# A change to a kernel

A Trainium2 kernel in raw Bass. Each change is traced through the code before it is run; then its result is given, and at the end why.

## The kernel

This version passes the check below. Parts that the changes do not touch are left out, as marked.

~~~python
from contextlib import ExitStack
import concourse.bass as bass
from concourse import mybir
F32 = mybir.dt.float32
F32R = mybir.dt.float32r
BF16 = mybir.dt.bfloat16
F16 = mybir.dt.float16
U32 = mybir.dt.uint32
I32 = mybir.dt.int32
ALU = mybir.AluOpType
ACT = mybir.ActivationFunctionType
AX = mybir.AxisListType
# ... lines 13 to 19 left out
def moe_attention_layer(nc, x, wq_t, wk_t, wv_t, wo_t, bq, bk, bv, bo, gate_t, beta,
                        gate_w, up_w, down_w, sh_gate, sh_up, sh_down, out):
    B, S, D = x.shape
# ... lines 23 to 26 left out
    T = S // P
# ... lines 28 to 37 left out
    NPAIR = (2 * B * S // HALF - E) // 2
    NSOLO = (2 * B * S + E * (HALF - 1)) // HALF - 2 * NPAIR
    NRUN = NPAIR + NSOLO
    NBARE = 2 * NBLK - 2 * NPAIR - NSOLO
# ... lines 42 to 50 left out
    with ctx:
# ... lines 52 to 55 left out
        psum = ctx.enter_context(nc.psum_tensor("psum", [P, 8, 512], F32))
        plain_arena = sb("plain_arena", [P, PLAIN_WORDS], F32)
        split_arena = sb("split_arena", [P, SPLIT_WORDS], F32R)
        def layout(arena, words):
            at = [0]
            def take(*shape):
# ... lines 62 to 64 left out
                assert at[0] + n <= words, (at[0] + n, words)
                view = arena[:, at[0]:at[0] + n]
                at[0] += n
# ... lines 68 to 73 left out
        before = sb("before", [P, P], BF16)
# ... lines 75 to 97 left out
        def after(eng, semaphore, value):
            if not (isinstance(value, int) and value <= 0):
                eng.wait_ge(semaphore, value)
# ... lines 101 to 144 left out
        both = plain_take(T, 2, E)
# ... lines 146 to 157 left out
        earlier = plain_take(E)
# ... lines 159 to 210 left out
        p_xhi = sem("p_xt_hi")
        p_xlo = sem("p_xt_lo")
# ... lines 213 to 226 left out
        p_ch = sem("p_columns_marked")
        p_ca = sem("p_columns_apart")
        MARKED = 5
        p_om = sem("p_order_summed")
        p_or = sem("p_order_read")
# ... lines 232 to 243 left out
        LN, RT, RUN_STEPS = 9, 24, 8
# ... lines 245 to 252 left out
        def at(t, r, q, k):
            b = t + k
            if isinstance(b, int) and not 0 <= b < B:
                return None, None, None
            return b, (r + k) % ROW_SLOTS, q + (r + k) // ROW_SLOTS
# ... lines 258 to 267 left out
        def p_sync(sp):
# ... lines 269 to 275 left out
            load(1, 1)
            sp.dma_start(wvg_raw[:, :, 0:D], wv_t.rearrange("(k p) n -> p k n", p=P)).then_inc(s_wvg, 16)
            sp.dma_start(wvg_raw[:, :, D:L], gate_t.rearrange("(k p) e -> p k e", p=P)).then_inc(s_wvg, 16)
            for n, (b, to) in enumerate(((bq, bqk[:, 0, :]), (bk, bqk[:, 1, :]), (bv, bv_col[:, :]))):
                sp.dma_start(to, b.rearrange("(k p) -> p k", p=P), allow_slow_non_contiguous=True
                             ).then_inc(s_small, 16)
            sp.dma_start(beta_sb[:, :], beta.partition_broadcast(P)).then_inc(s_small, 16)
            load(2, 2)
            load(3, 3)
            sp.dma_start(wo_raw[:, :, :], wo_t.rearrange("(k p) n -> p k n", p=P)).then_inc(s_wo, 16)
            sp.dma_start(bo_sb[:, :], bo.partition_broadcast(P)).then_inc(s_wo, 16)
            def turn(t, r, q):
                b, u, n = at(t, r, q, 4)
                if b is not None and t >= 0:
                    sp.wait_ge(p_xnr, t + 1)
                    load(b, u)
                b, u, n = at(t, r, q, -2)
                if b is not None and b < B - 1:
                    store_qk(sp, b, u % 2)
                b, u, n = at(t, r, q, 0)
                if b is not None:
                    v = u % 2
                    sp.wait_ge(p_vb, T * b + T)
                    sp.dma_start(v_d[ds(b, 1), :, :, :].rearrange("o p a c -> p (o a c)"),
                                 p_v[:, v, :, :].rearrange("p a c -> p (a c)")).then_inc(p_vst[v], 16)
            over_turns(turn)
        def p_gpsimd(pool):
            pool.memset(eps[:, :], EPS).then_inc(s_const, 1)
            pool.memset(ident[:, :], 0.0).then_inc(s_pz, 1)
            pool.wait_ge(s_pz, 1)
            pool.affine_select(out=ident[:, :], in_=ident[:, :], compare_op=ALU.not_equal, fill=1.0,
                               base=0, pattern=[[-1, P]], channel_multiplier=1).then_inc(s_const, 1)
            pool.memset(order_f[:, :], 0.0).then_inc(s_oz, 1)
            pool.iota(steps_i[:, 0:E], [[1, E]], base=0, channel_multiplier=0).then_inc(s_iota, 1)
            pool.iota(steps_i[:, E:2 * E], [[0, E]], base=0, channel_multiplier=1).then_inc(s_iota, 1)
            pool.iota(steps_i[:, 2 * E:2 * E + NC], [[1, NC]], base=0, channel_multiplier=0).then_inc(s_iota, 1)
            pool.memset(before[:, :], 1.0).then_inc(s_pz, 1)
            pool.memset(mask[:, :], 0.0).then_inc(s_pz, 1)
            pool.memset(ones[:, :], 1.0).then_inc(s_const, 1)
            pool.wait_ge(s_pz, 3)
            pool.affine_select(out=before[:, :], in_=before[:, :], compare_op=ALU.is_gt, fill=0.0,
                               base=0, pattern=[[1, P]], channel_multiplier=-1).then_inc(s_const, 1)
            pool.affine_select(out=mask[:, 0:P], in_=mask[:, 0:P], compare_op=ALU.is_ge,
                               fill=MASKED / SCALE, base=0, pattern=[[1, P]],
                               channel_multiplier=-1).then_inc(s_const, 1)
            pool.affine_select(out=mask[:, P:2 * P], in_=mask[:, P:2 * P], compare_op=ALU.is_ge,
                               fill=MASKED / SCALE, base=0, pattern=[[-1, P]],
                               channel_multiplier=1).then_inc(s_const, 1)
            pool.wait_ge(s_steps, 1)
            ROUND = 12582912.0
            def chain(b):
                k = [0]
                def then(ins):
                    k[0] += 1
                    ins.then_inc(p_ps, 1)
                    pool.wait_ge(p_ps, 6 * b + k[0])
                return then
            for b in range(B):
                v = b % 2
                flat = slot[:, b * T:(b + 1) * T, :].rearrange("p t k -> p (t k)")
                pool.wait_ge(p_at, b + 1)
                if b >= 2:
                    pool.wait_ge(p_om, b + 1)
                    pool.wait_ge(p_ch, (2 * T - MARKED) * (b - 1))
                then = chain(b)
                then(pool.tensor_copy(slot_at[:, :], flat))
                then(pool.tensor_scalar(slot_pc[:, 1, :], slot_at[:, :], 1.0 / P, 0.5 * (1 - P) / P, ALU.mult, ALU.add))
                then(pool.tensor_scalar(slot_pc[:, 1, :], slot_pc[:, 1, :], ROUND, None, ALU.add))
                then(pool.tensor_scalar(col_at[:, v, :], slot_pc[:, 1, :], -ROUND, None, ALU.add))
                then(pool.tensor_scalar(slot_pc[:, 0, :], col_at[:, v, :], -float(P), None, ALU.mult))
                then(pool.tensor_tensor(slot_pc[:, 0, :], slot_pc[:, 0, :], slot_at[:, :], ALU.add))
                for n in range(2 * T):
                    last = pool.tensor_scalar(in_row[:, v, n, :], steps_f[:, 0:P], slot_pc[:, 0, n:n + 1], None, ALU.is_equal)
                    if n < MARKED and b < B - 1:
                        a = b % FOUR * T + n // 2
                        pool.tensor_scalar(in_col[:, v, n, :], steps_f[:, :], col_at[:, v, n:n + 1],
                                           within[:, a:a + 1], ALU.is_equal, ALU.mult)
                last.then_inc(p_oh, 1)
        def p_tensor(pe):
            def turn_rows(b, v):
# ... lines 356 to 362 stand in the diff
                                            p_xn[:, v, a, c * P:(c + 1) * P], ident[:, :])
                last.then_inc(p_tr, 1)
            def queries_or_keys(b, v, k, chunks=range(KD)):
                for m in chunks:
                    pe.wait_ge(p_lo, 4 * b + 2 * k + m + 1)
# ... lines 368 to 376 stand in the diff
                        (lambda part, c=c: p_xt[:, v, part, c, a * P:(a + 1) * P],
                         lambda part, c=c: wvg[:, part, c, :]) for c in range(KD)]).then_inc(p_vm, 1)
            def prefix(b):
                pe.wait_ge(p_mb, b + 1)
                pe.wait_ge(p_xlo, min(b + 3, B) if isinstance(b, int) else b + 3)
                pe.matmul(psum[:, 0, 0:T * E], before[:, :], member[:, :, :].rearrange("p a e -> p (a e)"),
                          start=True, stop=False, skip_group_check=True)
                for a in range(T):
                    last = pe.matmul(
                        psum[:, 0, (a + 1) * E:(T + 1) * E].rearrange("p (n e) -> p n e", e=E), ones[:, :],
                        member[:, a:a + 1, :].to_broadcast([P, T - a, E]), start=False, stop=(a == T - 1),
                        skip_group_check=True)
                last.then_inc(p_pre, 1)
            def tokens_to_slots(b, v):
                pe.wait_ge(p_oh, b + 1)
                pe.wait_ge(p_ch, (2 * T - MARKED) * (b + 1))
                if b == B - 1:
                    pe.wait_ge(p_lastc, 1)
                pe.wait_ge(p_or, b + 1)
                for n in range(2 * T):
                    last = pe.matmul(psum[:, 1, 0:NC], in_row[:, v, n, :], in_col[:, v, n, :],
                                     start=(n == 0), stop=(n == 2 * T - 1))
                last.then_inc(p_om, 1)
            def rank_blocks():
                pe.wait_ge(p_hu, 1)
                pe.matmul(psum[:, 0, 64:66], before[:, :], halves_used[:, :], start=True, stop=True)
                pe.matmul(psum[:, 0, 66:68], ones[:, :], halves_used[:, :], start=True, stop=True).then_inc(p_rk, 1)
            def list_runs():
                pe.wait_ge(p_rs, RUN_STEPS)
                for n, (first, second) in enumerate(((own_f, own_f), (unit_id[:, 0:1], unit_id[:, 1:2]))):
                    at = 128 + 64 * n
                    pe.matmul(psum[0:1, 0, at:at + NLIST], first[0:NBLK, :], in_list[0:NBLK, 0:NLIST],
                              start=True, stop=False, skip_group_check=True)
                    last = pe.matmul(psum[0:1, 0, at + NPAIR:at + NLIST], second[0:NBLK, :], in_list[0:NBLK, NLIST:],
                                     start=False, stop=True, skip_group_check=True)
                last.then_inc(p_rl, 1)
            def turn(t, r, q):
                old_b, old_u, _ = at(t, r, q, -2)
# ... lines 415 to 422 stand in the diff
                    turn_rows(next_b, next_u % 2)
                elif done_b is not None and b is None:
                    prefix(done_b)
                if t == B + 1:
                    list_runs()
                    queries_or_keys(old_b, old_u, 1, (0,))
                    tokens_to_slots(old_b, old_u % 2)
                    queries_or_keys(old_b, old_u, 1, (1,))
                    return
                if old_b is not None:
                    queries_or_keys(old_b, old_u, 1)
# ... lines 434 to 443 stand in the diff
            over_turns(turn)
            pe.wait_ge(p_vb, T * B)
            for m in range(KD):
                for c in range(KD):
                    last = pe.matmul(psum[:, 6, m * B:(m + 1) * B], wvg_raw[:, c, m * P:(m + 1) * P], xsum[:, c, :],
                                     start=(c == 0), stop=(c == KD - 1))
            last.then_inc(p_vs, 1)
        def p_scalar(act):
            def root(g):
                w = len(GROUPS[g]) * T
                act.wait_ge(p_ln, LN * g + 3)
                act.activation(part[:, 9, 0:w], part[:, 4, 0:w], ACT.Sqrt, bias=eps[:, 0:1]).then_inc(p_root, 1)
            def normalise(b, u, n):
                v = u % 2
                g, k = GROUP_OF[b]
                act.wait_ge(p_ln, LN * g + LN)
                after(act, p_xst[v], 16 * pairs(u, n))
                after(act, p_tr, b - 1)
                for a in range(T):
                    last = act.activation(p_xn[:, v, a, :], p_x[:, u, a, :], ACT.Identity,
                                          bias=shifted[:, g % 2, k * T + a:k * T + a + 1],
                                          scale=rstd[:, g % 2, k * T + a:k * T + a + 1])
                last.then_inc(p_xnr, 1)
                act.wait_ge(p_xnr, b + 1)
                act.dma_start(xn_d[ds(b * S, S), :].rearrange("(a p) d -> p a d", p=P),
                              p_xn[:, v, :, :]).then_inc(p_xst[v], 16)
            def rows_hi(b, u):
                act.wait_ge(p_tr, b + 1)
                for c in range(KD):
                    act.activation(p_xt[:, u, 0, c, :], psum[:, c, :], ACT.Identity,
                                   accum_out=xsum[:, c, ds(b, 1)]).then_inc(p_xhi, 1)
            def proj_hi(b, u, n, k):
                v = u % 2
                if k == 0:
                    after(act, p_qst[v], 64 * pairs(u, n))
                for m in range(KD):
                    act.wait_ge(p_mm, 4 * b + 2 * k + m + 1)
                    act.activation(p_qk[:, v, k, 0, m, :], psum[:, 2 + 2 * k + m, :], ACT.Identity,
                                   bias=bqk[:, k, m:m + 1]).then_inc(p_hi, 1)
            def mark_column(b, u, n):
                done, a = (2 * T - MARKED) * b + n - MARKED, b % FOUR * T + n // 2
                act.wait_ge(p_ps, 6 * b + 4)
                after(act, p_ch, done if b == B - 1 and n == MARKED else done - 1)
                act.activation(apart[:, n % 2, :], steps_f[:, :], ACT.Abs, bias=col_at[:, u % 2, n:n + 1], scale=-1.0
                               ).then_inc(p_ca, 1)
                act.wait_ge(p_ca, done + 1)
                after(act, p_om, b + 1)
                act.activation(in_col[:, u % 2, n, :], apart[:, n % 2, :], ACT.Relu, bias=within[:, a:a + 1],
                               scale=within_neg[:, a:a + 1]).then_inc(p_ch, 1)
            def values_out(b, u, n, tiles):
                v = u % 2
                if tiles[0] == 0:
                    after(act, p_vst[v], 16 * pairs(u, n))
                    after(act, p_at, b - 1)
                for a in tiles:
                    act.wait_ge(p_vm, T * b + a + 1)
                    act.copy(p_v[:, v, a, :], psum[:, 6 + a % 2, 0:L]).then_inc(p_vb, 1)
            def turn(t, r, q):
                now, later, next_, old = (at(t, r, q, k) for k in (0, 2, 1, -2))
                if t == B + 1:
                    for n in range(MARKED, 2 * T):
                        mark_column(old[0], old[1], n)
                if old[0] is not None:
                    if isinstance(t, int) and t == 2:
                        act.wait_ge(s_small, 64)
                    proj_hi(*old, 0)
                if begins_group(t) is not None:
                    root(begins_group(t))
                if next_[0] is not None:
                    rows_hi(next_[0], next_[1])
                if old[0] is not None:
                    proj_hi(*old, 1)
                for a in range(T):
                    if now[0] is not None:
                        values_out(*now, (a,))
                    if old[0] is not None and t < B + 1 and a > 0 and MARKED + a - 1 < 2 * T:
                        mark_column(old[0], old[1], MARKED + a - 1)
                if later[0] is not None:
                    normalise(*later)
                if isinstance(t, int) and t == -2:
                    act.wait_ge(s_wqk, 32)
                    for n in range(2):
                        act.copy(wqk[:, 0, n, :, :].rearrange("p k n -> p (k n)"), wqk_raw[:, n, :]).then_inc(s_whi, 1)
                    act.wait_ge(s_wvg, 32)
                    act.copy(wvg[:, 0, :, :], wvg_raw[:, :, :]).then_inc(s_whi, 1)
            act.wait_ge(s_const, 1)
            over_turns(turn)
        def p_vector(dve):
            def chain(semaphore, total, b):
                k = [0]
                def then(ins):
                    k[0] += 1
                    assert k[0] <= total
                    ins.then_inc(semaphore, 1)
                    dve.wait_ge(semaphore, total * b + k[0])
                return then, k
            def statistics(b, u, n):
                g, k = GROUP_OF[b]
                dve.wait_ge(s_x[u], 16 * n + 16)
                for a in range(T):
                    last = dve.bn_stats(stats[:, g % 2, k * T + a, :], p_x[:, u, a, :])
                last.then_inc(p_bn, 1)
            def variance(g):
                w = len(GROUPS[g]) * T
                then, _ = chain(p_ln, LN, g)
                dve.wait_ge(p_bn, GROUPS[g][-1] + 1)
                m0, q0, m1, q1 = (stats[:, g % 2, 0:w, c] for c in (1, 2, 4, 5))
                dve.tensor_tensor(part[:, 0, 0:w], m0, m1, ALU.add)
                dve.tensor_tensor(part[:, 1, 0:w], m0, m1, ALU.subtract)
                then(dve.tensor_tensor(part[:, 2, 0:w], q0, q1, ALU.add))
                dve.tensor_scalar(mean[:, 0:w], part[:, 0, 0:w], 0.5, None, ALU.mult)
                then(dve.scalar_tensor_tensor(out=part[:, 3, 0:w], in0=part[:, 1, 0:w], scalar=0.25,
                                              in1=part[:, 1, 0:w], op0=ALU.mult, op1=ALU.mult))
                then(dve.scalar_tensor_tensor(out=part[:, 4, 0:w], in0=part[:, 2, 0:w], scalar=1.0 / D,
                                              in1=part[:, 3, 0:w], op0=ALU.mult, op1=ALU.add))
            def inverse_root(g):
                w, s = len(GROUPS[g]) * T, g % 2
                then, k = chain(p_ln, LN, g)
                k[0] = 3
                raw = part[:, 5, 0:w]
                dve.wait_ge(p_root, g + 1)
                then(dve.reciprocal(raw, part[:, 9, 0:w]))
                then(dve.scalar_tensor_tensor(out=part[:, 6, 0:w], in0=part[:, 4, 0:w], scalar=EPS,
                                              in1=raw, op0=ALU.add, op1=ALU.mult))
                then(dve.tensor_tensor(part[:, 7, 0:w], part[:, 6, 0:w], raw, ALU.mult))
                then(dve.tensor_scalar(part[:, 8, 0:w], part[:, 7, 0:w], -0.5, 1.5, ALU.mult, ALU.add))
# ... lines 570 to 628 left out
            def rows_lo(b, u):
# ... lines 630 to 633 left out
                last.then_inc(p_xlo, 1)
# ... lines 635 to 641 left out
            def token_places(b):
                g = b // FOUR
                here = order_f[:, :] if g == 0 else order_g[:, g - 1, :]
                dve.wait_ge(p_om, b + 3)
                dve.wait_ge(p_or, b + 1)
                if g > 0 and b % FOUR == 0:
                    dve.tensor_copy(here, psum[:, 1, 0:NC]).then_inc(p_or, 1)
                else:
                    dve.tensor_tensor(here, psum[:, 1, 0:NC], here, ALU.add).then_inc(p_or, 1)
                if g > 0 and b % FOUR == FOUR - 1:
                    dve.wait_ge(p_or, b + 2)
                    dve.tensor_scalar(order_t[:, :], here, 1.0, float(FOUR * S * g), ALU.min, ALU.mult)
                    dve.tensor_tensor(order_f[:, :], order_f[:, :], here, ALU.add).then_inc(p_os, 1)
                    dve.wait_ge(p_os, 2 * g - 1)
                    dve.tensor_tensor(order_f[:, :], order_f[:, :], order_t[:, :], ALU.add).then_inc(p_os, 1)
# ... lines 657 to 665 left out
            def first_state():
                then, _ = chain(p_first, 10, 0)
# ... lines 668 to 675 left out
                then(dve.tensor_scalar(fill[:, :], start[:, :], 0.0, -float(BLK), ALU.mult, ALU.add))
                then(dve.tensor_scalar(carry[:, :], start[:, :], 0.0, float(E), ALU.is_equal, ALU.mult))
                then(dve.tensor_scalar(turn_of[:, :], start[:, :], float(E - 1), -float(E), ALU.is_equal, ALU.mult))
                then(dve.tensor_scalar(turn_of[:, :], turn_of[:, :], 1.0, None, ALU.add))
                then(dve.tensor_scalar(within[:, :], steps_f[:, 0:FOUR * T], float(P), 1.0, ALU.mult, ALU.add))
                then(dve.tensor_scalar(within[:, :], within[:, :], column[:, 0:1], None, ALU.add))
                dve.tensor_scalar(within_neg[:, :], within[:, :], -1.0, None, ALU.mult)
                dve.tensor_scalar(block_end[:, :], column[:, :], 1.0, float(BLK), ALU.add, ALU.mult)
                dve.tensor_scalar(steps_one[:, :], steps_f[:, 0:NPAIR], 1.0, None, ALU.add)
                for h in range(2):
                    last = dve.tensor_scalar(unit_id[:, h:h + 1], column[:, :], 2.0, float(h), ALU.mult, ALU.add)
                last.then_inc(s_steps, 1)
            def block_use():
                then, k = chain(p_oc, 6, 0)
                flat = own_cmp[:, :, :].rearrange("p b e -> p (b e)")
                dve.tensor_scalar(flat, passed[:, :, :].rearrange("p b e -> p (b e)"), column[:, 0:1], None, ALU.is_le)
                then(dve.scalar_tensor_tensor(out=short[:, :], in0=behind[:, :], scalar=block_end[:, 0:1],
                                              in1=fill[:, :], op0=ALU.is_equal, op1=ALU.mult))
                then(dve.tensor_reduce(rows_used[:, 0:1], short[:, :], AX.X, ALU.add))
                then(dve.tensor_scalar(rows_used[:, 1:2], passed[:, B, E - 1:E], column[:, 0:1], None, ALU.is_gt))
                then(dve.scalar_tensor_tensor(out=rows_used[:, 2:3], in0=rows_used[:, 0:1], scalar=float(BLK),
                                              in1=rows_used[:, 1:2], op0=ALU.add, op1=ALU.mult))
                dve.tensor_scalar(halves_used[:, 0:1], rows_used[:, 2:3], float(HALF), None, ALU.is_gt)
                dve.tensor_scalar(halves_used[:, 1:2], rows_used[:, 2:3], 0.0, None, ALU.is_gt).then_inc(p_hu, 1)
                then(dve.tensor_tensor(own_cmp[:, :, :], own_cmp[:, :, :],
                                       turn_of[:, :].unsqueeze(1).to_broadcast([P, B + 1, E]), ALU.mult))
                then(dve.tensor_reduce(own_f[:, :], flat, AX.X, ALU.add))
                assert k[0] == 6
            def run_places():
                then, k = chain(p_rs, RUN_STEPS, 0)
                pairs_before, used_before = ranks[:, 0:1], ranks[:, 1:2]
                paired = pair_at[:, 0:1]
                dve.wait_ge(p_hu, 1)
                dve.wait_ge(p_rk, 1)
                dve.tensor_scalar(unused[:, :], halves_used[:, :], 0.0, None, ALU.is_equal)
                then(dve.tensor_copy(ranks[:, :], psum[:, 0, 64:68]))
                dve.tensor_scalar(solo_at[:, 0:1], pairs_before, float(NPAIR), -2.0, ALU.min, ALU.mult)
                dve.tensor_tensor(solo_at[:, 1:2], pairs_before, used_before, ALU.add)
                dve.scalar_tensor_tensor(out=bare_at[:, 0:1], in0=ranks[:, 2:3], scalar=-2.0 * NPAIR,
                                         in1=ranks[:, 3:4], op0=ALU.add, op1=ALU.add)
                then(dve.scalar_tensor_tensor(out=paired, in0=pairs_before, scalar=float(NPAIR),
                                              in1=halves_used[:, 0:1], op0=ALU.is_lt, op1=ALU.mult))
                dve.tensor_tensor(solo_at[:, 2:3], solo_at[:, 0:1], solo_at[:, 1:2], ALU.add)
                dve.tensor_tensor(bare_at[:, 1:2], unit_id[:, 1:2], solo_at[:, 1:2], ALU.subtract)
                for h in range(2):
                    dve.scalar_tensor_tensor(out=picked[:, h:h + 1], in0=paired, scalar=0.0,
                                             in1=halves_used[:, 1 - h:2 - h], op0=ALU.is_equal, op1=ALU.mult)
                then(dve.scalar_tensor_tensor(out=pair_at[:, 1:2], in0=pairs_before, scalar=1.0, in1=paired,
                                              op0=ALU.add, op1=ALU.mult))
                then(dve.tensor_tensor(bare_at[:, 2:3], bare_at[:, 1:2], bare_at[:, 0:1], ALU.add))
                for h in range(2):
                    dve.scalar_tensor_tensor(out=place_of[:, 0, h:h + 1], in0=solo_at[:, 2:3], scalar=float(h + 1),
                                             in1=picked[:, h:h + 1], op0=ALU.add, op1=ALU.mult)
                then(dve.tensor_tensor(bare_at[:, 3:4], bare_at[:, 2:3], unused[:, 1:2], ALU.add))
                for h in range(2):
                    last = dve.tensor_tensor(place_of[:, 1, h:h + 1], bare_at[:, 2 + h:3 + h], unused[:, 1 - h:2 - h],
                                             ALU.mult)
                then(last)
                then(dve.tensor_tensor(listed_at[:, :], place_of[:, 0, :], place_of[:, 1, :], ALU.add))
                dve.tensor_scalar(in_list[:, 0:NPAIR], steps_one[:, :], pair_at[:, 1:2], None, ALU.is_equal)
                for h in range(2):
                    at = NPAIR + h * (NSOLO + NBARE)
                    last = dve.tensor_scalar(in_list[:, at:at + NSOLO + NBARE], steps_one[:, 0:NSOLO + NBARE],
                                             listed_at[:, h:h + 1], None, ALU.is_equal)
                then(last)
                assert k[0] == RUN_STEPS
            def last_columns():
                v = (B - 1) % 2
                dve.wait_ge(p_ps, 6 * (B - 1) + 4)
                for n in range(MARKED):
                    a = (B - 1) % FOUR * T + n // 2
                    last = dve.tensor_scalar(in_col[:, v, n, :], steps_f[:, :], col_at[:, v, n:n + 1],
                                             within[:, a:a + 1], ALU.is_equal, ALU.mult)
                last.then_inc(p_lastc, 1)
            def order_known():
                dve.wait_ge(p_os, 2 * (B // FOUR - 1))
                dve.tensor_scalar(order[:, :], order_f[:, :], -1.0, 0.0, ALU.add, ALU.max).then_inc(p_ord, 1)
            def run_list():
                dve.wait_ge(p_rl, 1)
                dve.tensor_copy(sched[0:1, :, :], psum[0:1, 0, 128:256].rearrange("p (n w) -> p n w", n=2)[:, :, 0:NLIST]
# ... lines 756 to 761 stand in the diff
                    statistics(*ahead)
                if begins_group(t) is not None:
                    variance(begins_group(t))
                if done[0] is not None:
                    choose(done[0], done[1])
                if begins_group(t) is not None:
                    inverse_root(begins_group(t))
                if isinstance(t, int) and t == -2:
                    first_state()
                    split_weights()
                if next_[0] is not None:
                    rows_lo(next_[0], next_[1])
                if isinstance(t, int) and t == B:
                    allot(done[0])
                if t == B + 1:
                    run_places()
                    last_columns()
                    run_list()
                    proj_lo(old[0], old[1], 0)
                    token_places(old[0])
                    order_known()
                    proj_lo(old[0], old[1], 1)
                    return
                if old[0] is not None:
                    proj_lo(old[0], old[1], 0)
                    proj_lo(old[0], old[1], 1)
                if done[0] is not None and not (isinstance(t, int) and t == B):
# ... lines 789 to 796 stand in the diff
        split_take = layout(split_arena, SPLIT_WORDS)
        split_take(2, KD, D)
        c_w = split_take(2, 2, 3, 1024)
        c_xt = split_take(2, 2, KD, S)
        c_h = split_take(2, 2, MC, S)
        b_k = split_take(G, 2, S)
        plain_take = layout(plain_arena, PLAIN_WORDS)
        c_x = plain_take(T, D)
        c_sg = plain_take(2, S)
        c_y = plain_take(2, T, D)
        c_hf = plain_take(2, S)
        c_zeros = plain_take(D)
        plain_take(3840 - D)
        c_raw = plain_take(3, 1024)
        RUNS = ((True, 0), (False, 0), (True, 1), (True, 2), (False, 1), (True, 3))
        ROUNDS = NPAIR // 4
        assert NPAIR % 4 == 0 and NSOLO == 2 * ROUNDS + 1
        b_raw = plain_take(3, 1024)
        b_w = c_w[:, 1, :, :, :]
        b_q = c_h[:, 1, :, :, :].rearrange("p a m s -> p (a m s)").rearrange("p (g c s) -> p g c s", g=G, c=2)
        b_ldw = sem("b_shared_loaded")
        b_whi = sem("b_shared_hi")
        b_wlo = sem("b_shared_lo")
        b_kz = sem("b_k_zeroed")
        b_nz = sem("b_maxima_zeroed")
        c_ldw = [sem(f"c_raw_loaded{n}") for n in range(3)]
        c_ldx = sem("c_rows_gathered")
        c_tr = sem("c_transposed")
        c_xhi = sem("c_xt_hi")
        c_xlo = sem("c_xt_lo")
        c_whi = sem("c_w_hi")
        c_wlo = sem("c_gate_up_w_lo")
        c_dlo = sem("c_down_w_lo")
        c_ix = sem("c_run_rows_staged")
        c_zero = sem("c_zero_rows_ready")
        c_bare = sem("c_unused_rows_zeroed")
        c_gu = sem("c_gate_up")
        c_silu = sem("c_silu")
        c_mul = sem("c_hidden")
        c_hhi = sem("c_hidden_hi")
        c_hlo = sem("c_hidden_lo")
        c_dn = sem("c_down")
        c_yc = sem("c_y_copied")
        c_st = [sem(f"c_y_stored{u}") for u in range(2)]
        def gate_up(pe, m, out, w, xt):
            for n in range(2):
                last = split_products(pe, out(m, n), [
                    (lambda part, c=c: w(part, n, c * M + m * P, P), lambda part, c=c: xt(part, c))
                    for c in range(KD)])
            return last
        def down(pe, m, tiles, h, w):
            for a in range(tiles):
                for k, (p, q) in enumerate(PASSES):
                    last = pe.matmul(psum[:, 6 + a // 2, (a % 2) * D:(a % 2 + 1) * D],
                                     h(p, m, a), w(q, 2, m * D, D),
                                     start=(m == 0 and k == 0 and a % 2 == 0), stop=(m == MC - 1 and k == 2),
                                     skip_group_check=True)
            return last
        def is_last(i):
            return isinstance(i, int) and i == ROUNDS
        def product(m, n, wide):
            if wide:
                return psum[:, 2 * (m % 2) + n, :]
            return psum[:, m, n * HALF:(n + 1) * HALF]
        def run(i, k):
            if k == len(RUNS):
                i, k = i + 1, 0
            if is_last(i):
                return len(RUNS) * ROUNDS, False, NPAIR, TILES[-1] * ROUNDS
            wide, at = RUNS[k]
            place = 4 * i + at if wide else NPAIR + 1 + 2 * i + at
            return len(RUNS) * i + k, wide, place, TILES[-1] * i + TILES[k]
        TILES = [0]
        for wide, _ in RUNS:
            TILES.append(TILES[-1] + (T if wide else T // 2))
        def over_runs(eng, body):
            with eng.Fori(0, ROUNDS - 1) as i:
                for k in range(len(RUNS)):
                    body(i, k)
            for k in range(len(RUNS)):
# ... lines 877 to 907 left out
        def load_qk(sp, b, g):
            hold_after(sp, b_t, 32 * b + 8 * g + 8 - 32)
            for par in range(2):
                at = 64 * par
                for k, (dram, tile) in enumerate(((q_d, b_q), (k_d, b_k))):
                    rows = dram[ds(b, 1), g * 64:(g + 1) * 64, :, :].rearrange(
                        "o (p q d) w s -> q (o d) w p s", q=2, d=DH)[par]
                    sp.dma_start(tile[at:at + 16, g, :, :].bitcast(F32), rows[:, k, :, :]).then_inc(b_ldqk[g], 16)
                    sp.dma_start(tile[at + 16:at + 48, g, :, :].bitcast(F32), rows.rearrange("d w p s -> (d w) p s")
                                 ).then_inc(b_ldqk[g], 16)
        def c_sync(sp):
# ... lines 919 to 946 left out
            def body(i, k):
# ... lines 948 to 956 left out
                n, _, _, _ = run(i, k)
                _, _, place, _ = run(i, k + 1)
# ... lines 959 to 964 left out
        def c_gpsimd(pool):
            def gather(i, k):
                n, wide, place, _ = run(i, k)
                v, tiles = k % 2, (T if wide else T // 2)
                unit = pool.value_load(sched[0:1, 1, ds(place, 1)], min_val=0, max_val=2 * NBLK - (2 if wide else 1))
                pool.tensor_copy(run_ix[:, v, 0:tiles], order[:, ds(2 * unit, tiles)]).then_inc(c_ix, 1)
                hold(pool, c_ix, n + 1)
                for a in range(tiles):
# ... lines 973 to 975 left out
            def down_lo(i, k):
                n, _, _, _ = run(i, k)
# ... lines 978 to 996 left out
            def body(i, k):
                if is_last(i):
                    return
                n, wide, _, _ = run(i, k)
# ... lines 1001 to 1009 left out
        def c_tensor(pe):
            def turn(wide):
                tiles = T if wide else T // 2
                for c in range(KD):
                    for a in range(tiles):
# ... lines 1015 to 1019 left out
            def body(i, k):
                n, wide, _, _ = run(i, k)
                u, tiles = k % 2, (T if wide else T // 2)
                cols = tiles * P
                w = lambda part, n, at, cols: c_w[:, u, part, n, at:at + cols]
                pe.wait_ge(c_xlo, n + 1)
                pe.wait_ge(c_wlo, 2 * n + 2)
                for m in range(MC):
                    if wide:
                        pe.wait_ge(c_mul, 4 * n + m + 1)
                    elif m % 2 == 0:
# ... lines 1031 to 1033 left out
                if not is_last(i):
                    _, wide_next, _, gathered = run(i, k + 1)
# ... lines 1036 to 1039 left out
                for m in range(MC):
                    pe.wait_ge(c_hlo, 4 * n + m + 3)
                    last = down(pe, m, tiles, lambda part, m, a: c_h[:, u, part, m, a * P:(a + 1) * P], w)
                last.then_inc(c_dn, 1)
            over_runs(pe, body)
        def c_scalar(act):
# ... lines 1046 to 1068 left out
            def body(i, k):
                n, wide, place, _ = run(i, k)
                u, tiles = k % 2, (T if wide else T // 2)
                cols = tiles * P
# ... lines 1073 to 1096 left out
                act.dma_start(y_d[ds(HALF * unit, tiles * P), :].rearrange("(a p) d -> p a d", p=P),
                              c_y[:, u, 0:tiles, :]).then_inc(c_st[u], 16)
# ... lines 1099 to 1101 left out
        def c_vector(dve):
# ... lines 1103 to 1131 left out
            def body(i, k):
                n, wide, _, _ = run(i, k)
                u, tiles = k % 2, (T if wide else T // 2)
                cols = tiles * P
# ... lines 1136 to 1156 left out
                for h in range(tiles // 2):
# ... lines 1158 to 1338 left out
        def b_tensor(pe):
            def scores(b, r):
# ... lines 1341 to 1343 left out
                for par in range(2):
                    rows = slice(64 * par, 64 * par + 48)
                    after(pe, b_mx, 32 * b + 2 * r + par - 1)
# ... lines 1347 to 1353 left out
            def turn_maxima(b, g):
                pe.wait_ge(b_mx, 32 * b + 8 * g + 8)
                after(pe, b_nlo, 4 * b + g)
                if g == 0:
                    after(pe, b_xlo, 2 * b - 1)
                pe.transpose(psum[:, 5, 0:P], b_nm[:, g % 2, :], ident[:, :]).then_inc(b_nt, 1)
            def scores_t(b, r):
# ... lines 1361 to 1364 left out
                after(pe, b_ex, 32 * b + 2 * r)
# ... lines 1366 to 1375 left out
            def values(b, g):
# ... lines 1377 to 1381 left out
                after(pe, b_ue, 4 * b + g)
# ... lines 1383 to 1402 left out
            def gate_or_up(b, m, n):
                if n == 0:
                    if m == 0:
                        pe.wait_ge(b_xlo, 2 * b + 2)
                        after(pe, b_fin, 2 * (b - 1) + 1)
                    else:
                        pe.wait_ge(b_gt, 4 * b + m)
                elif m == 0:
                    after(pe, b_fin, 2 * (b - 1) + 2)
# ... lines 1412 to 1466 left out
        def b_scalar(act):
            def maxima_hi(b, g):
                act.wait_ge(b_nt, 4 * b + g + 1)
                after(act, b_ldm[g % 2], 16 * (2 * b + g // 2))
# ... lines 1471 to 1479 left out
            def exponentials(b, r):
# ... lines 1481 to 1483 left out
                if r % 4 == 0:
                    after(act, b_pv, 4 * b + g - 1)
# ... lines 1486 to 1490 left out
            def interleave_values(b, g):
                s = g % 2
                act.wait_ge(b_ldv[s], 16 * (2 * b + g // 2) + 16)
                after(act, b_pv, 4 * b + g - 1)
                act.copy(b_v[:, s, :, :, 0].rearrange("p a c -> p (a c)"), b_vd[:, s, :, :].rearrange("p a c -> p (a c)")
                         ).then_inc(b_vc, 1)
            def copy_sums(b, g):
                act.wait_ge(b_pv, 4 * b + g + 1)
                after(act, b_zl[g % 2], 16 * (2 * b + g // 2))
                after(act, b_ul[g % 2], 16 * (2 * b + g // 2))
                act.copy(b_u[:, g % 2, :], psum[:, 4, :]).then_inc(b_ue, 1)
                c, at = g // 2, 32 * (g % 2)
                act.wait_ge(b_ue, 4 * b + g + 1)
                if g % 2 == 0:
                    after(act, b_clo, 2 * b + c - 1)
                act.dma_start(b_zc[at:at + 32, c, :], b_u[1:P:32, g % 2, :]).then_inc(b_zl[g % 2], 16)
                act.dma_start(b_uc[2 * at:2 * at + 64, c, :], b_u[0:P:2, g % 2, :]).then_inc(b_ul[g % 2], 16)
# ... lines 1508 to 1513 left out
            def silu(b, m):
                act.wait_ge(b_gu, 4 * b + m + 1)
                after(act, b_gt, 4 * b + m)
# ... lines 1517 to 1523 left out
            def stage(b):
# ... lines 1525 to 1527 left out
                after(act, b_ga[1], 64 * b)
# ... lines 1529 to 1532 left out
            def stage_total(b):
                after(act, b_clo, 2 * b)
# ... lines 1535 to 1585 left out
        def b_vector(dve):
            def masked_max(b, r):
                g, p, half = r // 4, r % 4 // 2, r % 2
                for par in range(2):
                    hold(dve, b_s, 32 * b + 2 * r + par + 1)
                    for i in (2 * half, 2 * half + 1):
                        cols, at = (P if i == 0 else 2 * P), (i % 2) * 2 * P
                        col = p * 4 + i
                        last = dve.tensor_tensor_reduce(
                            b_junk[:, 2 * par + i % 2, 0:cols], psum[:, par, at:at + cols],
# ... lines 1596 to 1598 left out
            def maxima_lo(b, g):
                dve.wait_ge(b_nhi, 4 * b + g + 1)
                after(dve, b_ldl[g % 2], 16 * (2 * b + g // 2))
                dve.tensor_tensor(b_m[0:16, g % 2, 1, :], psum[0:16, 5, 0:P],
                                  b_m[0:16, g % 2, 0, :].bitcast(F32), ALU.subtract).then_inc(b_nlo, 1)
            def gate_factor(b, m):
                dve.wait_ge(b_silu, 4 * b + m + 1)
                after(dve, b_mul, 4 * b + m)
                dve.scalar_tensor_tensor(out=b_gg[:, :], in0=b_sg[:, :], scalar=1.0, in1=psum[:, 7, :],
                                         op0=ALU.add, op1=ALU.mult).then_inc(b_gt, 1)
            def hidden(b, m):
                dve.wait_ge(b_up, 4 * b + m + 1)
                dve.wait_ge(b_gt, 4 * b + m + 1)
                after(dve, b_hlo, 4 * b + m - 1)
                dve.tensor_tensor(b_hf[:, m % 2, :], psum[:, 6, :], b_gg[:, :], ALU.mult).then_inc(b_mul, 1)
            def reciprocals(b, c):
                for s in range(2):
                    dve.wait_ge(b_zl[s], 16 * (2 * b + c) + 16)
                after(dve, b_rs, 16 * (2 * b + c - 1))
# ... lines 1618 to 1651 left out
        def _(sp):
# ... lines 1653 to 1656 left out
        def _(pool):
# ... lines 1658 to 1661 left out
        def _(act):
# ... lines 1663 to 1667 left out
        def _(dve):
# ... lines 1669 to 1673 left out
        def _(pe):
# ... lines 1675 to 1704 left out
~~~

## The check

Each version is built for the chip and then run in the instruction-level simulator with its race detector on. The run must end, and the outputs must be finite and agree with the reference within bounds. A version can fail by a data race, a semaphore race, a deadlock, NaN or inf, wrong values, a read of memory that it has not written, or a refusal by the build. The simulator fills memory that was never written with NaN and refuses most reads of bytes that still belong to an earlier tile.

## Change 1, to the kernel above

~~~diff
--- before.py
+++ after.py
@@ -356,7 +356,7 @@
                 pe.wait_ge(p_xnr, b + 1)
                 after(pe, p_xlo, b)
                 after(pe, p_rd, b - 2)
-                after(pe, p_or, b - 2)
+                after(pe, p_or, b - 3)
                 for c in range(KD):
                     for a in range(T):
                         last = pe.transpose(psum[:, c, a * P:(a + 1) * P],
@@ -368,9 +368,10 @@
                     split_products(pe, psum[:, 2 + 2 * k + m, :], [
                         (lambda part, c=c: wqk[:, part, k, c, m * P:(m + 1) * P],
                          lambda part, c=c: p_xt[:, v, part, c, :]) for c in range(KD)]).then_inc(p_mm, 1)
-            def values_and_logits(b, v):
-                pe.wait_ge(p_xlo, b + 1)
-                for a in range(T):
+            def values_and_logits(b, v, tiles):
+                if tiles[0] == 0:
+                    pe.wait_ge(p_xlo, b + 1)
+                for a in tiles:
                     after(pe, p_vb, T * b + a - 1)
                     out = psum[:, 6 + a % 2, 0:L]
                     split_products(pe, out, [
@@ -415,8 +416,11 @@
                 done_b, _, _ = at(t, r, q, -1)
                 b, u, _ = at(t, r, q, 0)
                 next_b, next_u, _ = at(t, r, q, 1)
+                listed_b, listed_u, _ = at(t, r, q, -3)
                 if t == B + 1:
                     rank_blocks()
+                if t == B:
+                    tokens_to_slots(listed_b, listed_u % 2)
                 if old_b is not None:
                     queries_or_keys(old_b, old_u, 0)
                 if next_b is not None:
@@ -434,10 +438,13 @@
                 if b is not None:
                     if isinstance(b, int) and b == 0:
                         pe.wait_ge(s_wlo, 3)
-                    values_and_logits(b, u)
+                    values_and_logits(b, u, (0, 1))
+                    if listed_b is not None:
+                        tokens_to_slots(listed_b, listed_u % 2)
+                    values_and_logits(b, u, (2, 3))
                     if done_b is not None:
                         prefix(done_b)
-                if old_b is not None:
+                if t == B:
                     tokens_to_slots(old_b, old_u % 2)
             pe.sem_inc(p_om, 2)
             pe.wait_ge(s_const, 6)
@@ -756,6 +763,8 @@
                                 ).then_inc(p_own, 1)
             def turn(t, r, q):
                 ahead, later, next_, done, old = (at(t, r, q, k) for k in (3, 2, 1, -1, -2))
+                if t == B:
+                    token_places(t - 3)
                 if t <= 0:
                     statistics(*later)
                 if t >= 0 and ahead[0] is not None:
@@ -789,8 +798,9 @@
                     allot(done[0])
                 if t == B:
                     block_use()
-                if old[0] is not None:
                     token_places(old[0])
+                elif t >= 3:
+                    token_places(t - 3)
             dve.sem_inc(p_lo, 2 * KD)
             dve.sem_inc(p_or, 1)
             over_turns(turn)
~~~

### Trace

1. The diff, hunk by hunk.
 - `turn_rows`: the wait on `p_or` drops from `b - 2` to `b - 3`. It guards PSUM banks 0 and 1, which the transposes write.
 - `values_and_logits`: takes `tiles`. The `p_xlo` wait is made only when tile 0 is among them. Banks 6 and 7.
 - PE `turn`, first part: new `listed_b` (offset -3). At `t == B`, `tokens_to_slots(B-3)` runs first. Bank 1, `p_om`.
 - PE `turn`, second part: values for tiles 0 and 1, then `tokens_to_slots(t-3)`, then tiles 2 and 3, then `prefix(t-1)`. The tail call remains only for `t == B`.
 - DVE `turn`: `token_places(t-3)` at the start of turn B, `token_places(B-2)` after `block_use`, and otherwise `token_places(t-3)` at the end when `t >= 3`.

2. Coverage of the calls. On PE, turns 3..B-1 give slots 0..B-4, turn B gives B-3 and B-2, and turn B+1 gives B-1. On DVE, turns 3..B-1 give 0..B-4, turn B gives B-3 and B-2, and turn B+1 gives B-1. Each batch occurs once, in order, on both engines.

3. Counts. `pe.sem_inc(p_om, 2)` sets p_om to 2, so tokens(b) leaves it at b+3, which matches `dve.wait_ge(p_om, b + 3)`. `dve.sem_inc(p_or, 1)` sets p_or to 1, so places(b) leaves it at b+2. tokens(b) waits for `p_or >= b + 1`, that is places(b-1). The arithmetic is consistent with the later placement.

4. Does the lowered wait in `turn_rows` expose bank 1? In turn t it handles batch t+1 and now waits for `p_or >= t-2`, that is places 0..t-4 finished. The last tokens call before it on PE is tokens(t-4), in turn t-1. Its read by `token_places(t-4)` has therefore ended before the transposes overwrite bank 1. For t=5: p_or >= 3 means places(0) and places(1), and tokens(1) was in turn 4. This direction is ordered.

5. Can the moved calls deadlock? For turn t=5, tokens(2) needs p_oh >= 3 (pool batch 2), p_ch >= 9 (marks of batches 0..2) and p_or >= 3. ACT marks batch 2 in turn 4. That mark waits for `p_om >= 3`, which is tokens(0), issued in PE turn 3. Pool batch 2 waits for p_om >= 3 too. Places(1) ends DVE turn 4. All of this precedes PE turn 5, and no cycle appears. In turn B, places(B-3) at the start of DVE needs only the first PE call of that turn, and places(B-2) needs the PE tail after `prefix(B-1)`, whose inputs come from `choose` earlier on DVE. No cycle here either.

6. Is the other direction on bank 1 ordered? In turn t PE runs, in order: queries(t-2,0), `turn_rows(t+1)`, queries(t-2,1), values(t) tiles 0 and 1, tokens(t-3). `turn_rows(t+1)` transposes into `psum[:, c, ...]` for the KD chunks. KD is 2: `2 + 2 * k + m` must place k=1 after k=0, and `dve.sem_inc(p_lo, 2 * KD)` fits four products per batch. So c=1 fills bank 1. `rows_hi(t+1)` on ACT reads `psum[:, c, :]` into `p_xt`. The body of `rows_lo` is left out, but it ends with `p_xlo`. tokens(t-3) then writes `psum[:, 1, 0:NC]` with `start=(n == 0)`, into the very bank that ACT reads. The question is which wait places that read before this write.

7. What the old order had. Before the change `prefix(t-1)` stood ahead of the tokens call and waits for `p_xlo >= min(b + 3, B)` with b=t-1, that is t+2: rows_lo(t+1) finished. That wait covered bank 1 for the tokens call as well. Now `prefix` stands after it.

8. Waits left ahead of tokens(t-3), taking t=5 (rows of batch 6 in bank 1):
 - values(5) waits for `p_xlo >= 6`: rows_lo of batches 0..5 only. Batch 6 would need 7.
 - Tile 0 waits for p_vb >= 19 and tile 1 for p_vb >= 20: `values_out` through batch 4, which ACT did in turn 4. `p_vb` has no visible head start, since `pe.wait_ge(p_vb, T * B)` is its final total.
 - queries(3,1) with m=1 waits for `p_lo >= 4*3+2+1+1 = 16`. With 4 preset, that is 12 real increments: batches 0..2, whose last came in DVE turn 4.
 - tokens(2) itself waits for p_oh >= 3, p_ch >= 9 and p_or >= 3, all from turn 4 or earlier, as in step 5.
 ACT's `rows_hi(6)` is in ACT turn 5, after `proj_hi(3, .., 0)`. None of these waits depends on ACT turn 5.

9. Could a transitive path close it? The first wait in that turn implying ACT turn 5 has passed `rows_hi(6)` is tile 2's p_vb >= 21, that is `values_out(5, 0)`, which ACT issues after `rows_hi(6)`. Tile 2 is issued after tokens(2). So the edge arrives one call too late. `pool` batch 2 depends on `p_at` from choose(2), well before. No path remains.

10. Effect on the machine. PE goes on through queries and two value tiles while ACT may still be in `proj_hi(old, 0)`, waiting for transposes or copying. The Trainium skill on PSUM says that a TensorE write and a ScalarE or VectorE access to the same bank and quadrant at once raise an error and give wrong data, and that the chip neither arbitrates nor stalls. If the write lands first, `p_xt` of batch t+1 would take slot sums. The order is a matter of timing, but the missing edge is fixed in the code.

11. Which turns have it? It needs `next_b` and `listed_b` both present: t from 3 to B-2. At t=B-1 no `turn_rows` runs. In turns B and B+1 bank 1 holds no row transposes, because `prefix(B-2)` in turn B-1 waits for p_xlo >= B. So the two B turns are clean. The value of B is left out, but groups of FOUR with `g > 0` paths point to enough turns.

12. Remaining places. `in_row` and `in_col` are double buffered and reused after p_om >= b+1, which is tokens(b-2); this holds. `last_columns` relies on p_ps of the final pool batch, which waited for tokens(B-3); that holds. Tiles (0,1) and (2,3) keep the bank 6/7 waits.

13. Weighing. Counts, coverage and progress hold. The one fault found is bank 1: `tokens_to_slots(t-3)` against `rows_hi(t+1)` (and the lo step), unordered because `prefix` no longer precedes it. A race detector should report this before any wrong value is compared.

Verdict before the run: it fails with a data race (chance of passing: 5 in 100).

### Result

The version failed with a data race.

~~~text
PsumBankConflict: PSUM bank conflict (core 0): Activation READ(psum) and the earlier PE WRITE(psum) both use PSUM bank 1, partitions 0-31, and nothing orders them: the earlier instruction is PE instruction #185 and engine Activation is only synchronized with PE instructions through #158.
Prior Instruction I-8347 :  PE Matmult out=[dt.float32@psum_set+512:[[4096, 128], [1, 156]]] in=[dt.float16@plain_arena_set+24376:[[40960, 128], [1, 156]], dt.float16@plain_arena_set+35360:[[40960, 128], [1, 128]]] start_tensor_calc=False stop_tensor_calc=False tile_size=(128, 128) tile_position=(0, 0) 
Current Instruction I-2685 : ACT Activation out=[dt.float32r@split_arena_set+4640:[[29696, 128], [1, 512]], dt.float32@xsum_set+20:[[32, 128], [1, 1]]] in=[dt.float32@psum_set+512:[[4096, 128], [1, 512]], 0, 1, 0] func=ActivationFunctionType.Identity  update:S[p_xt_hi]++1
~~~

## Trying a fix

Step 6 found this fault, and steps 7 and 8 its missing wait. The Matmult is a `tokens_to_slots` product, 156 columns in bank 1. The Activation is `rows_hi` reading `psum[:, 1, :]`. PE needs `p_xlo` for batch `b + 4` before it writes.

~~~diff
--- before.py
+++ after.py
@@ -391,4 +391,5 @@
             def tokens_to_slots(b, v):
                 pe.wait_ge(p_oh, b + 1)
+                pe.wait_ge(p_xlo, min(b + 5, B) if isinstance(b, int) else b + 5)
                 pe.wait_ge(p_ch, (2 * T - MARKED) * (b + 1))
                 if b == B - 1:
~~~

In turn t the call has b = t-3, so `b + 5` counts `rows_lo` through batch t+1, the old guard of `prefix`. The cap at B serves the last turns. Deadlock is the new risk: `rows_hi(t+1)` precedes `values_out(t)` on ACT, and `rows_lo(t+1)` likely needs nothing from tiles 2 and 3. Unprinted waits in `choose` and `allot` leave some doubt, yet passing is likely. Chance of passing: 87 in 100.

The patched version failed with a data race.

~~~text
RaceCondition: Single-core race (core 0)
WRITE(plain_arena) without proper synchronization with prior op READ(plain_arena) which is Activation instruction #315, but this WRITE is only synchronized with Activation instructions through #314.
Prior Instruction I-3266 : ACT Activation wait:S[p_order_summed]>=13 out=[dt.float16@plain_arena_set+25156:[[40960, 128], [1, 156]]] in=[dt.float32@plain_arena_set+13436:[[20480, 128], [1, 156]], dt.float32@plain_arena_set+17523:[[20480, 128], [1, 1]], dt.float32@plain_arena_set+17539:[[20480, 128], [1, 1]], 0] func=ActivationFunctionType.Relu  update:S[p_columns_marked]++1
[cut]
~~~

### A second try, on top of the first

The bank 1 message is gone; a fault that it hid now shows. The message is cut before the writer. Its reader waits for `p_om` 13, so it is a `Relu` of `mark_column` for batch 12. That Relu reads `apart[:, n % 2, :]`. Columns 5, 6 and 7 are marked, so column 7 and the next batch's column 5 share slot 1. The wait `done - 1` leaves out exactly the last mark, as #314 against #315 shows. In most turns `normalise` covers it by waiting for its own later `p_xnr`, but turn 14 normalises nothing. Formerly `tokens_to_slots(12)` closed PE turn 14; change 1 moved it behind value tile 1 of turn 15. Column 5 needs `done` in every batch, and its own wait supplies that directly.

~~~diff
--- before.py
+++ after.py
@@ -492,5 +492,5 @@
                 done, a = (2 * T - MARKED) * b + n - MARKED, b % FOUR * T + n // 2
                 act.wait_ge(p_ps, 6 * b + 4)
-                after(act, p_ch, done if b == B - 1 and n == MARKED else done - 1)
+                after(act, p_ch, done if n == MARKED else done - 1)
                 act.activation(apart[:, n % 2, :], steps_f[:, :], ACT.Abs, bias=col_at[:, u % 2, n:n + 1], scale=-1.0
                                ).then_inc(p_ca, 1)
~~~

Column 5 now waits for all earlier marks, which include the last reader of slot 1; columns 6 and 7 keep a sufficient `done - 1`. The awaited increments come from ACT instructions already issued, so no cycle arises, and batch 0 skips the wait. Turn B is also covered. The remaining risk is another order that the late `tokens_to_slots` call formerly gave, in lines left out. Chance of passing: 85 in 100.

The patched version passed the check.

The pass shows both races gone in the simulator; the patched version was not run on a chip. The patch cures them, for both waits add missing edges. That `p_xlo` also implies the end of `rows_hi` rests on the left-out body of `rows_lo`; the run agrees with it. Nothing printed shows a chip meeting the `apart` race, whose reader and, by inference, writer are both ScalarE instructions. Value tiles 2 and 3 now wait behind `p_xlo` for batch t+1, so that overlap is given up. "Column 5 needs `done` in every batch" says too much: most turns were covered by `normalise`. That turn 14 normalises nothing rests on B = 16. No printed line of code states it, but the 32-word row of `xsum` in the first message fits KD = 2 chunks of B = 16 columns.

## Why change 1 failed

The deciding rule comes from the messages, and from the Trainium skill on PSUM: TensorE writing and ScalarE reading one bank and quadrant together gives errors and wrong data. A run on a chip can go wrong; even without overlap, the slot sums replace the transposed rows if the write lands before they are copied. For `apart`, a slot may be rewritten once a wait of its writer covers the slot's last read, directly or through another engine.

The trace in hindsight. Steps 6 to 9 decided the first fault. They hold, though step 9's naming of `choose` as the source of `p_at` rests on left-out lines; `allot` is as possible, and it too would come before turn 5. The worked turn t=5 also recounts, though the message likely shows t=3, the first turn of step 11's range. Step 6's lo body and step 11's B are left out; neither carries the verdict. Step 1 says too much of the wait on `p_or`: the read that `token_places` counts there is of bank 1 alone.

Step 12 passed over `apart`, and step 13 counted one fault. The run of the first try showed the second, and the patched version closes it. In turn B no such gap opens: the tokens call stands first there, and the later `p_mm` wait covers the earlier marks.

To carry over. When a call that writes shared memory, such as a PSUM bank, is moved ahead of another call, list the waits inside the call it jumped over. Check that each reader of the old contents is still ordered before the write, and in PSUM that each access by another engine to that bank and quadrant is still ordered against it. Then list the waits inside the moved call itself, and check what other engines gained from its earlier place.
